# A change to a kernel

A Trainium2 kernel in Tile. Each change is traced through the code before it is run; then its result is given, and at the end why.

## The kernel

This version passes the check below. Parts that the changes do not touch are left out, as marked.

~~~python
import math
from contextlib import ExitStack
import concourse.bass as bass
import concourse.tile as tile
from concourse import mybir
from concourse._compat import with_exitstack
from concourse.masks import make_identity
F32 = mybir.dt.float32
I32 = mybir.dt.int32
AF = mybir.ActivationFunctionType
ALU = mybir.AluOpType
AX = mybir.AxisListType
PSUM = bass.MemoryType.PSUM
DRAM = bass.MemoryType.DRAM
P = 128
B, S, D = 4, 512, 512
T = B * S
NT = T // P
TB = S // P
DC = D // P
N = 64
KSET = 4
HEADS = 16
HD = D // HEADS
# ... lines 25 to 27 left out
HC = CAP - P
NT2 = 3 * E0 // 2
NSLOT = E0 * CAP
E1, I1 = 8, 352
NT4 = (2 * T + E1 * (P - 1)) // P
NS4 = NT4 * P
NROW = 9
NW = 3
WROW = 2 * DC * I1
GROUPS = [[0, 1, 2, 4], [5, 6, 8, 9], [10, 12, 13, 14], [3, 7, 11, 15]]
EARLY = 2
PLACE = {t: (g, j) for g, ts in enumerate(GROUPS) for j, t in enumerate(ts)}
EPS = 1e-5
BIG = 3.0e38
SENT = -3.3e38
HIT = 3.3e38
@with_exitstack
def flamingo_gated(
    ctx: ExitStack,
    tc: tile.TileContext,
    x, ctxs, kblk, vblk, itok, g_xattn, g_ffn,
# ... lines 49 to 52 left out
):
    nc = tc.nc
    V, A, G, PE = nc.vector, nc.scalar, nc.gpsimd, nc.tensor
    const = ctx.enter_context(tc.tile_pool(name="const", bufs=1))
    dram = ctx.enter_context(tc.tile_pool(name="dram", bufs=1, space=DRAM))
    sm = ctx.enter_context(tc.tile_pool(name="sm", bufs=2))
    work = ctx.enter_context(tc.tile_pool(name="work", bufs=2))
    ps_t = ctx.enter_context(tc.tile_pool(name="ps_t", bufs=2, space=PSUM))
    ps = ctx.enter_context(tc.tile_pool(name="ps", bufs=2, space=PSUM))
    h_dram = dram.tile([T, D + E0], F32, name="h_dram")
    y2_dram = dram.tile([2 * T + 3 * P, D], F32, name="y2_dram")
    tbl_dram = dram.tile([NSLOT, 1], F32, name="tbl_dram")
    h4_dram = dram.tile([T, D], F32, name="h4_dram")
    slot_dram = dram.tile([NS4, 2], F32, name="slot_dram")
    y4_dram = dram.tile([2 * T, D], F32, name="y4_dram")
    xs = []
    for t in range(NT):
        xt = const.tile([P, D], F32, name=f"x{t}")
        nc.sync.dma_start(out=xt, in_=x[t * P : (t + 1) * P, :])
        xs.append(xt)
        if t == 0:
            wq_sb = []
            for ec in range(DC):
                wq = work.tile([P, D], F32, name=f"wq{ec}", tag="row", bufs=NROW)
                nc.sync.dma_start(out=wq, in_=w_q[ec * P : (ec + 1) * P, :])
                wq_sb.append(wq)
            descT_sb = const.tile([P, DC, N], F32, name="descT_sb")
            nc.sync.dma_start(out=descT_sb, in_=descT)
            bq_sb = const.tile([P, DC], F32, name="bq_sb")
            nc.sync.dma_start(out=bq_sb, in_=b_q)
            itok_sb = const.tile([P, TB, KSET], I32, name="itok_sb")
            nc.sync.dma_start(out=itok_sb, in_=itok.rearrange("(s p) k -> p s k", p=P))
            gx = const.tile([P, 2], F32, name="gx")
            nc.sync.dma_start(out=gx, in_=g_xattn.partition_broadcast(P))
            gf = const.tile([P, 2], F32, name="gf")
            nc.sync.dma_start(out=gf, in_=g_ffn.partition_broadcast(P))
            ctx_sb = const.tile([N, B, D], F32, name="ctx_sb")
            nc.sync.dma_start(out=ctx_sb, in_=ctxs.rearrange("b n d -> n b d"))
            gate0_sb = const.tile([P, DC, E0], F32, name="gate0_sb")
            nc.sync.dma_start(out=gate0_sb, in_=gate0T)
            bias0_sb = const.tile([P, E0], F32, name="bias0_sb")
            nc.sync.dma_start(out=bias0_sb, in_=bias0.partition_broadcast(P))
            gate1_sb = const.tile([P, DC, E1], F32, name="gate1_sb")
# ... lines 96 to 98 left out
    ident = const.tile([P, P], F32, name="ident")
    make_identity(nc, ident)
    ones = const.tile([P, P], F32, name="ones")
    V.memset(ones, 1.0)
    tri = const.tile([P, P], F32, name="tri")
    G.affine_select(
        out=tri, in_=ones, compare_op=ALU.is_gt, fill=0.0, base=0,
        pattern=[[1, P]], channel_multiplier=-1,
    )
    inv_n = const.tile([N, P], F32, name="inv_n")
    V.memset(inv_n, 1.0 / N)
    iota_i = const.tile([P, N], I32, name="iota_i")
    G.iota(iota_i, pattern=[[1, N]], base=0, channel_multiplier=0)
    iota_f = const.tile([P, N], F32, name="iota_f")
    V.tensor_copy(iota_f, iota_i)
    tokid = const.tile([P, NT], I32, name="tokid")
    G.iota(tokid, pattern=[[P, NT]], base=0, channel_multiplier=1)
    tok1 = const.tile([P, NT], F32, name="tok1")
    V.tensor_scalar(tok1, tokid, 1.0, None, ALU.add)
    scope12 = ExitStack()
    sm12 = scope12.enter_context(tc.tile_pool(name="sm12", bufs=2))
    ci = sm12.tile([P, 2, E0], I32, name="ci", bufs=1)
# ... lines 121 to 124 left out
    negc = sm12.tile([P, 2, E0], F32, name="negc", bufs=1)
    V.tensor_scalar(negc, ci, -1.0, None, ALU.mult)
    V.tensor_scalar(negc[:, 0, :], negc[:, 0, :], float(NSLOT), None, ALU.add)
    par = sm12.tile([P, NT2 // 3, 3], F32, name="par", bufs=1)
# ... lines 129 to 131 left out
    dump_i = sm12.tile([P, NT2 // 3, 3], I32, name="dump_i", bufs=1)
    G.iota(dump_i, pattern=[[0, NT2 // 3], [P, 3]], base=2 * T, channel_multiplier=1)
    dump = sm12.tile([P, NT2 // 3, 3], F32, name="dump", bufs=1)
    V.tensor_copy(dump, dump_i)
    V.tensor_tensor(dump, dump, par, ALU.subtract)
    zero = work.tile([P, D], F32, name="zero", tag="row", bufs=NROW)
    V.memset(zero, 0.0)
    nc.sync.dma_start(out=tbl_dram.rearrange("(p c) o -> p (c o)", p=P), in_=zero[:, :NT2])
    for r in range(3):
        nc.sync.dma_start(out=y2_dram[2 * T + r * P : 2 * T + (r + 1) * P, :], in_=zero)
    for b in range(B):
        pmn = ps.tile([P, D], F32, name=f"pmn{b}", tag="o")
        PE.matmul(pmn, lhsT=inv_n, rhs=ctx_sb[:, b, :], start=True, stop=True)
        mean = work.tile([P, D], F32, name=f"mean{b}", tag="row", bufs=NROW)
        A.mul(mean, pmn, gx[:, 1:2])
# ... lines 147 to 149 left out
        t = b * TB + TB - 1
        nc.sync.dma_start(out=y2_dram[T + t * P + N : T + (t + 1) * P, :], in_=zero[N:, :])
    for t in [t for ts in GROUPS[EARLY:] for t in ts]:
        nc.sync.dma_start(out=y2_dram[t * P : (t + 1) * P, :], in_=zero)
    nc.sync.dma_start(out=slot_dram.rearrange("(t p) k -> p t k", p=P), in_=zero[:, : 2 * NT4])
    wbuf = [const.tile([P, WROW + 3 * D], F32, name=f"wbuf{w}") for w in range(NW)]
    itok_f = sm12.tile([P, TB, KSET], F32, name="itok_f", bufs=1)
    V.tensor_copy(itok_f, itok_sb)
    mask = sm12.tile([P, TB, N], F32, name="mask", bufs=1)
    for s in range(TB):
        V.tensor_scalar(mask[:, s, :], iota_f, itok_f[:, s, 0:1], None, ALU.is_equal)
        for k in range(1, KSET):
            V.scalar_tensor_tensor(
                mask[:, s, :], iota_f, itok_f[:, s, k : k + 1], mask[:, s, :], ALU.is_equal, ALU.max
            )
    negm = sm12.tile([P, TB, N], F32, name="negm", bufs=1)
    V.tensor_scalar(negm, mask, 1.0, BIG, ALU.subtract, ALU.mult)
    pm = ps.tile([P, DC, N], F32, name="pm", tag="g")
    for dc in range(DC):
# ... lines 169 to 173 left out
    mT = sm12.tile([P, DC, N], F32, name="mT", bufs=1)
    V.tensor_copy(mT, pm)
    pb = ps.tile([1, N], F32, name="pb", tag="u")
    for ec in range(DC):
        PE.matmul(
            pb, lhsT=bq_sb[:, ec : ec + 1], rhs=descT_sb[:, ec, :], start=(ec == 0), stop=(ec == DC - 1)
        )
    bq_desc = sm12.tile([1, N], F32, name="bq_desc", bufs=1)
    V.tensor_copy(bq_desc, pb)
    def rsqrt(a, n, tag):
        y = sm.tile([P, n], F32, name=f"rs_{tag}", tag=f"rs_{tag}")
        w = sm.tile([P, n], F32, name=f"rw_{tag}", tag=f"rw_{tag}")
        V.tensor_scalar(y.bitcast(I32), a.bitcast(I32), -0.5, 1597463007.0, ALU.mult, ALU.add)
        for _ in range(4):
            V.tensor_tensor(w, y, y, ALU.mult)
            V.scalar_tensor_tensor(w, w, -0.5, a, ALU.mult, ALU.mult)
            V.scalar_tensor_tensor(y, w, 1.5, y, ALU.add, ALU.mult)
        return y
    def exp_neg(e, a, n, tag):
        magic = 12582912.0
        c = sm.tile([P, n], F32, name=f"ec_{tag}", tag=f"ec_{tag}")
        m = sm.tile([P, n], F32, name=f"em_{tag}", tag=f"em_{tag}")
        q = sm.tile([P, n], F32, name=f"eq_{tag}", tag=f"eq_{tag}")
        V.tensor_scalar(c, a, -87.0, None, ALU.max)
        V.tensor_scalar(m, c, 1.4426950408889634, magic, ALU.mult, ALU.add)
        V.tensor_scalar(m, m, magic, None, ALU.subtract)
        V.scalar_tensor_tensor(c, m, -0.693359375, c, ALU.mult, ALU.add)
        V.scalar_tensor_tensor(c, m, 2.12194440e-4, c, ALU.mult, ALU.add)
        V.tensor_scalar(q, c, 1.0 / 5040.0, None, ALU.mult)
        for k in range(6, 0, -1):
            V.scalar_tensor_tensor(q, q, 1.0 / math.factorial(k), c, ALU.add, ALU.mult)
        V.tensor_scalar(c.bitcast(I32), m, 127.0, 8388608.0, ALU.add, ALU.mult)
        V.scalar_tensor_tensor(e, q, 1.0, c, ALU.add, ALU.mult)
    def ln_stats(tiles, tag):
        n = len(tiles)
        s6 = sm.tile([P, n, 6], F32, name=f"s6_{tag}", tag="s6")
        mv = sm.tile([P, n, 2], F32, name=f"mv_{tag}", tag="mv")
        for j, t in enumerate(tiles):
            V.bn_stats(s6[:, j, :], xs[t])
            V.bn_aggr(mv[:, j, :], s6[:, j, :])
        a = sm.tile([P, n], F32, name=f"va_{tag}", tag="va")
        V.tensor_scalar(a, mv[:, :, 1], EPS, None, ALU.add)
        return mv, rsqrt(a, n, "ln")
    def normalize(dst, t, mv, rstd, j):
        V.tensor_scalar(dst, xs[t], mv[:, j, 0:1], rstd[:, j : j + 1], ALU.subtract, ALU.mult)
    def transposed(dst, src, name, part=slice(0, P)):
        pt = ps_t.tile([P, DC, P], F32, name=name, tag="pt")
        for c in range(DC):
            PE.transpose(pt[:, c, :], src[:, c * P : (c + 1) * P], ident)
        A.copy(dst, pt[:, :, part])
    def top_picks(s, k, width, pad, tag, n=TB):
        v8 = sm.tile([P, n, 8], F32, name=f"v8_{tag}", tag=f"v8_{tag}")
        rep = sm.tile([P, n, 8], F32, name=f"rep_{tag}", tag=f"rep_{tag}")
        mr = sm.tile([P, n, width + pad], F32, name=f"mr_{tag}", tag=f"mr_{tag}")
# ... lines 228 to 238 left out
    def stage1(b):
        tiles = [b * TB + j for j in range(TB)]
        mv, rstd = ln_stats(tiles, f"a{b}")
        pss = ps.tile([P, TB, N], F32, name=f"pss{b}", tag="g")
        for j, t in enumerate(tiles):
            xn = work.tile([P, D], F32, name=f"xn{t}", tag="xn")
            normalize(xn, t, mv, rstd, j)
            xnT = work.tile([P, DC, P], F32, name=f"xnT{t}", tag="xnT", bufs=3)
# ... lines 247 to 250 left out
        s = sm12.tile([P, TB, N + 6], F32, name=f"s1_{b}", tag="s1")
# ... lines 252 to 254 left out
        d = sm12.tile([P, TB], F32, name=f"d1_{b}", tag="d1")
        V.tensor_tensor(d, v8[:, :, 1], v8[:, :, 0], ALU.subtract)
        e = sm12.tile([P, TB], F32, name=f"e1_{b}", tag="e1")
        exp_neg(e, d, TB, "a")
        w1 = sm12.tile([P, TB], F32, name=f"w1_{b}", tag="w1")
        V.tensor_scalar(w1, e, 1.0, None, ALU.add)
        V.reciprocal(w1, w1)
        w2 = sm12.tile([P, TB], F32, name=f"w2_{b}", tag="w2")
        V.tensor_tensor(w2, e, w1, ALU.mult)
        wa = sm12.tile([P, TB, N], F32, name=f"wa_{b}", tag="wa")
        wb = sm12.tile([P, TB, N], F32, name=f"wb_{b}", tag="wb", bufs=1)
# ... lines 266 to 274 left out
        pw = ps_t.tile([N, TB, P], F32, name=f"pw{b}", tag="pt")
        for j in range(TB):
            PE.transpose(pw[:, j, :], wa[:, j, :], ident)
        wT = work.tile([N, TB, P], F32, name=f"wT{b}", tag="xnT", bufs=3)
        A.copy(wT, pw)
        for j, t in enumerate(tiles):
            po = ps.tile([P, D], F32, name=f"po1_{t}", tag="o")
            PE.matmul(po, lhsT=wT[:, j, :], rhs=ctx_sb[:, b, :], start=True, stop=True)
            V.scalar_tensor_tensor(xs[t], po, gx[:, 0:1], xs[t], ALU.mult, ALU.add)
    lnT = [const.tile([P, DC, S], F32, name=f"lnT{g}") for g in range(B)]
    def cols(t):
        g, j = PLACE[t]
        return lnT[g][:, :, j * P : (j + 1) * P]
    cum = const.tile([P, E0], F32, name="cum")
    V.memset(cum, 0.0)
    def route2(b):
        tiles = [b * TB + j for j in range(TB)]
        n = TB * E0
        mv, rstd = ln_stats(tiles, f"b{b}")
        pl = ps.tile([P, TB, E0], F32, name=f"pl{b}", tag="g")
        hs = []
        for j, t in enumerate(tiles):
            h = work.tile([P, D + E0], F32, name=f"h{t}", tag="row", bufs=NROW)
# ... lines 298 to 305 left out
        lg = sm12.tile([P, n], F32, name=f"lg{b}", tag="lg")
        V.tensor_copy(lg, pl.rearrange("p j e -> p (j e)"))
        u = sm12.tile([P, n], F32, name=f"u{b}", tag="u2")
        w = sm12.tile([P, n], F32, name=f"w{b}", tag="w2_")
        z = sm12.tile([P, n], F32, name=f"z{b}", tag="z2")
# ... lines 311 to 323 left out
        sc = sm12.tile([P, TB, E0], F32, name=f"sc{b}", tag="sc")
        V.tensor_tensor(sc.rearrange("p j e -> p (j e)"), w, rs, ALU.mult)
        s = sm12.tile([P, TB, E0 + 2], F32, name=f"s2_{b}", tag="s2")
# ... lines 327 to 329 left out
        _, mr = top_picks(s, K0, E0, 2, "b")
        sel = sm12.tile([P, TB, E0], F32, name=f"sel{b}", tag="sel")
        V.tensor_scalar(sel, mr[:, :, :E0], HIT, None, ALU.is_equal)
        V.tensor_tensor(sc, sc, sel, ALU.mult)
        r = sm12.tile([P, TB], F32, name=f"r{b}", tag="r2")
# ... lines 335 to 340 left out
        pp = ps.tile([P, TB, E0], F32, name=f"pp{b}", tag="u")
# ... lines 342 to 345 left out
        pos = sm12.tile([P, TB, E0], F32, name=f"pos{b}", tag="pos")
        V.tensor_copy(pos, pp)
        key = sm12.tile([P, TB, E0], F32, name=f"key{b}", tag="key")
# ... lines 349 to 351 left out
        hf = sm12.tile([P, TB, E0], F32, name=f"hf{b}", tag="hf")
# ... lines 353 to 358 left out
        k8 = sm12.tile([P, TB, 8], F32, name=f"k8_{b}", tag="k8")
        for j in range(TB):
            V.max(out=k8[:, j, :], in_=key[:, j, :])
        addr8 = sm12.tile([P, TB, 8], I32, name=f"addr8_{b}", tag="addr8")
# ... lines 363 to 378 left out
    def load_w0(w, wgu_d, wd_d):
        wgu = wbuf[w % NW][:, : 2 * DC * I0].rearrange("p (c i) -> p c i", c=DC)
        wd = wbuf[w % NW][:, 2 * DC * I0 :][:, : I0 // P * D].rearrange("p (c d) -> p c d", d=D)
        nc.sync.dma_start(out=wgu, in_=wgu_d)
        nc.sync.dma_start(out=wd, in_=wd_d)
        return wgu, wd
    def shared0(g, wgu, wd):
        it = work.tile([P, I0 // P, S], F32, name=f"it0s_{g}", tag="it")
        for ic in range(I0 // P):
            pg = ps.tile([P, S], F32, name=f"pg0s_{g}_{ic}", tag="g")
            pu = ps.tile([P, S], F32, name=f"pu0s_{g}_{ic}", tag="u")
            for i0, p_ in ((0, pg), (I0, pu)):
                for c in range(DC):
                    PE.matmul(
                        p_, lhsT=wgu[:, c, i0 + ic * P : i0 + (ic + 1) * P], rhs=lnT[g][:, c, :],
                        start=(c == 0), stop=(c == DC - 1),
                    )
            sg = work.tile([P, 512], F32, name=f"sg0s_{g}_{ic}", tag="sg")
            A.activation(sg, pg, AF.Silu)
            V.tensor_tensor(it[:, ic, :], sg, pu, ALU.mult)
            V.tensor_scalar(it[:, ic, :], it[:, ic, :], LIMIT0, -LIMIT0, ALU.min, ALU.max)
        for j, t in enumerate(GROUPS[g]):
            po = ps.tile([P, D], F32, name=f"po0s_{t}", tag="o")
            for ic in range(I0 // P):
                PE.matmul(
                    po, lhsT=it[:, ic, j * P : (j + 1) * P], rhs=wd[:, ic, :],
                    start=(ic == 0), stop=(ic == I0 // P - 1),
                )
            V.scalar_tensor_tensor(xs[t], po, gf[:, 0:1], xs[t], ALU.mult, ALU.add)
# ... lines 408 to 412 left out
    tb = sm12.tile([P, NT2], F32, name="tb", bufs=1)
    nc.sync.dma_start(out=tb, in_=tbl_dram.rearrange("(p c) o -> p (c o)", p=P))
    get2 = const.tile([P, NT2], I32, name="get2")
# ... lines 416 to 419 left out
    put2 = const.tile([P, NT2], I32, name="put2")
    V.tensor_tensor(put2, dumpf, tb, ALU.add)
    weights, rows0, xbTs, sgs, its = {}, {}, {}, {}, {}
    def parts0(i):
        q, r = divmod(i, 3)
        if r == 1:
            return [(slice(0, HC), 2 * q), (slice(HC, P), 2 * q + 1)]
        return [(slice(0, P), 2 * q + r // 2)]
    def weights0(i):
        for _, e in parts0(i):
            if e not in weights:
                weights[e] = load_w0(1 + e, wgu0[e], wd0[e])
    def get0(i):
        rows0[i] = work.tile([P, D + E0], F32, name=f"xb{i}", tag="row", bufs=NROW)
        G.indirect_dma_start(
            out=rows0[i],
            out_offset=None,
            in_=h_dram[:, :],
            in_offset=bass.IndirectOffsetOnAxis(ap=get2[:, i : i + 1], axis=0),
            bounds_check=T - 1,
            oob_is_err=False,
        )
    def in0(i):
        xbTs[i] = work.tile([P, DC, P], F32, name=f"xbT{i}", tag="xnT", bufs=3)
        transposed(xbTs[i], rows0[i], f"ptb{i}")
    def up0(i):
        xbT, xb = xbTs.pop(i), rows0.pop(i)
        gu = ps.tile([P, 2 * I0], F32, name=f"gu{i}", tag="g")
# ... lines 448 to 453 left out
        sg = work.tile([P, 512], F32, name=f"sgb{i}", tag="sg")
# ... lines 455 to 460 left out
    def turn0(i):
        pt = ps.tile([P, I0 // P, P], F32, name=f"ptj{i}", tag="u")
        sg = sgs.pop(i)
        for ic in range(I0 // P):
            PE.transpose(pt[:, ic, :], sg[:, ic * P : (ic + 1) * P], ident)
        its[i] = work.tile([P, I0 // P, P], F32, name=f"itb{i}", tag="it")
        A.copy(its[i], pt)
    def down0(i):
        it = its.pop(i)
        po = ps.tile([P, D], F32, name=f"pob{i}", tag="o")
# ... lines 471 to 476 left out
        y = work.tile([P, D], F32, name=f"y{i}", tag="row", bufs=NROW)
# ... lines 478 to 496 left out
    by_hand.enter_context(tc.manual_schedule(engines={mybir.EngineType.PE, mybir.EngineType.DVE}))
# ... lines 498 to 515 left out
    c4 = ctx.enter_context(tc.tile_pool(name="c4", bufs=1))
    def views4(w):
        wgu = wbuf[w % NW][:, :WROW].rearrange("p (a c i) -> p a c i", a=2, c=DC)
        return wgu, wbuf[w % NW][:, WROW:].rearrange("p (c d) -> p c d", d=D)
    chunks = [(0, P), (P, P), (2 * P, I1 - 2 * P)]
    def load_shared4(u, w):
        wgu, wd = views4(w)
        nc.sync.dma_start(out=wgu[:, 0], in_=wsg1[u])
        nc.sync.dma_start(out=wgu[:, 1], in_=wsu1[u])
        wd_d = wsd1[u]
        nc.sync.dma_start(out=wd[:, 0:2, :], in_=wd_d[0 : 2 * P, :].rearrange("(c p) d -> p c d", p=P))
        nc.sync.dma_start(out=wd[: I1 - 2 * P, 2, :], in_=wd_d[2 * P :, :])
        if u == 0:
            nc.sync.dma_start(out=wd[I1 - 2 * P : I1 - 2 * P + 1, 2, :], in_=sdb1[None, :])
    W4 = 2 + E0
    s4 = c4.tile([P, NT, E1 + 6], F32, name="s4")
    v84 = c4.tile([P, NT, 8], F32, name="v84")
    mr4 = c4.tile([P, NT, E1 + 6], F32, name="mr4")
    rep4 = c4.tile([P, NT, 8], F32, name="rep4")
    G.memset(s4[:, :, E1:], SENT)
    G.memset(rep4, SENT)
    def fetch(t):
        g, _ = PLACE[t]
        terms = (0, T) if g >= EARLY else (T,)
        if g < EARLY:
            nc.sync.dma_start(out=xs[t], in_=y2_dram[t * P : (t + 1) * P, :])
        for r in terms:
            yk = work.tile([P, D], F32, name=f"yk{t}_{r}", tag="row", bufs=NROW)
            nc.sync.dma_start(out=yk, in_=y2_dram[r + t * P : r + (t + 1) * P, :])
            V.tensor_tensor(xs[t], xs[t], yk, ALU.add)
    def sums4(g):
        for t in GROUPS[g]:
            fetch(t)
    rows4n = {}
    def norm4(g):
        mv, rstd = ln_stats(GROUPS[g], f"d{g}")
        for j, t in enumerate(GROUPS[g]):
            rows4n[t] = work.tile([P, D], F32, name=f"xn4_{t}", tag="row", bufs=NROW)
            normalize(rows4n[t], t, mv, rstd, j)
            nc.sync.dma_start(out=h4_dram[t * P : (t + 1) * P, :], in_=rows4n[t])
    def turn_in4(g):
        for t in GROUPS[g]:
            transposed(cols(t), rows4n.pop(t), f"pt4_{t}")
    def logits4(g):
        pl = ps.tile([P, TB, E1], F32, name=f"pl4_{g}", tag="u")
        for j, t in enumerate(GROUPS[g]):
            for c in range(DC):
                PE.matmul(
                    pl[:, j, :], lhsT=cols(t)[:, c, :], rhs=gate1_sb[:, c, :],
                    start=(c == 0), stop=(c == DC - 1),
                )
        def take():
            q = slice(g * TB, (g + 1) * TB)
            V.tensor_copy(s4[:, q, :E1], pl)
            for j in range(g * TB, (g + 1) * TB):
                V.max(out=v84[:, j, :], in_=s4[:, j, :E1])
            V.tensor_copy(rep4[:, q, :2], v84[:, q, :2])
            for j in range(g * TB, (g + 1) * TB):
                V.match_replace(
                    out=mr4[:, j, :], in_to_replace=rep4[:, j, :], in_values=s4[:, j, :], imm_value=HIT
                )
        return take
    load_shared4(0, W4)
    cmask = c4.tile([P, N], F32, name="cmask")
    for h in range(2):
        G.affine_select(
            out=cmask[h * N : (h + 1) * N, :], in_=ones[h * N : (h + 1) * N, :N], compare_op=ALU.is_ge,
            fill=0.0, base=0, pattern=[[-1, N]], channel_multiplier=1,
        )
    cneg = c4.tile([P, N], F32, name="cneg")
    V.tensor_scalar(cneg, cmask, 1.0, 10000.0, ALU.subtract, ALU.mult)
    inv_sqrt_hd = 1.0 / math.sqrt(HD)
    def keys3(b):
        kb = c4.tile([P, DC, 4, N], F32, name=f"kb{b}", tag="kb", bufs=2)
        vb = c4.tile([P, HEADS // 2, 2, HD], F32, name=f"vb{b}", tag="vb", bufs=2)
        nc.sync.dma_start(out=kb, in_=kblk[b])
        nc.sync.dma_start(out=vb, in_=vblk[b])
        return kb, vb
    def stage3(pair):
        bs = (2 * pair, 2 * pair + 1)
        kbs, vbs = zip(*[keys3(b) for b in bs])
        last = [b * TB + TB - 1 for b in bs]
        mv, rstd = ln_stats(last, f"c{pair}")
        yield
        qs = []
        for j, t in enumerate(last):
            q = work.tile([P, D], F32, name=f"q{t}", tag="xn")
            normalize(q, t, mv, rstd, j)
            qs.append(q)
        yield
        qTs = []
        for q, t in zip(qs, last):
            qT = work.tile([P, DC, N], F32, name=f"qT{t}", tag="xnT", bufs=3)
            transposed(qT, q, f"ptq{t}", part=slice(P - N, P))
            qTs.append(qT)
        yield
        at = lnT[B - 1][:, 0:2, :].rearrange("p c (h k) -> p (c h) k", k=N)
        aT = lnT[B - 1][:, 2:4, :].rearrange("p c (r m) -> p (c r) m", m=P)
        pqs = []
        for half in range(2):
            pq = ps.tile([P, 8, N], F32, name=f"pq{pair}_{half}", tag="g")
            for j, b in enumerate(bs):
                for cc in range(2):
                    c = 2 * half + cc
                    PE.matmul(
                        pq[j * N : (j + 1) * N, 4 * cc : 4 * cc + 4, :],
                        lhsT=qTs[j][:, c, :], rhs=kbs[j][:, c, :, :], start=True, stop=True,
                    )
            pqs.append(pq)
        yield
        for half, pq in enumerate(pqs):
            V.scalar_tensor_tensor(
# ... lines 628 to 631 left out
        mx = sm.tile([P, HEADS], F32, name=f"mx{pair}", tag="mx")
# ... lines 633 to 640 left out
        for half in range(2):
            pt = ps_t.tile([P, 4, P], F32, name=f"pta{pair}_{half}", tag="pt")
# ... lines 643 to 647 left out
        for j, b in enumerate(bs):
            pa = ps.tile([P, D], F32, name=f"pa{b}", tag="o")
# ... lines 650 to 659 left out
    gb_sb = c4.tile([P, 2, 3], F32, name="gb_sb")
    ub_sb = c4.tile([P, 2, 3], F32, name="ub_sb")
    nc.sync.dma_start(out=gb_sb, in_=sgb1)
    nc.sync.dma_start(out=ub_sb, in_=sub1)
    def shared4(u, w, g):
        wgu, wd = views4(w)
        it = work.tile([P, 3, S], F32, name=f"it1_{u}_{g}", tag="it")
        extra = 1 if u == 0 else 0
        if extra:
            G.memset(it[I1 - 2 * P : I1 - 2 * P + 1, 2, :], 1.0)
        for ic, (i0, ni) in enumerate(chunks):
            pg = ps.tile([P, S], F32, name=f"pg1_{u}_{g}_{ic}", tag="g")
            pu = ps.tile([P, S], F32, name=f"pu1_{u}_{g}_{ic}", tag="u")
            for a, p_ in enumerate((pg, pu)):
                for c in range(DC):
                    PE.matmul(
                        p_[:ni, :], lhsT=wgu[:, a, c, i0 : i0 + ni], rhs=lnT[g][:, c, :],
                        start=(c == 0), stop=(c == DC - 1),
                    )
            yield
            sg = work.tile([P, S], F32, name=f"sg1_{u}_{g}_{ic}", tag="sg")
            A.activation(sg[:ni, :], pg[:ni, :], AF.Silu, bias=gb_sb[:ni, u, ic : ic + 1])
            V.scalar_tensor_tensor(
                it[:ni, ic, :], pu[:ni, :], ub_sb[:ni, u, ic : ic + 1], sg[:ni, :], ALU.add, ALU.mult
            )
            yield
        for j, t in enumerate(GROUPS[g]):
            po = ps.tile([P, D], F32, name=f"po1_{u}_{t}", tag="o")
            for ic, (_, ni) in enumerate(chunks):
                k = ni + (extra if ic == 2 else 0)
                PE.matmul(
                    po, lhsT=it[:k, ic, j * P : (j + 1) * P], rhs=wd[:k, ic, :],
                    start=(ic == 0), stop=(ic == 2),
                )
            V.scalar_tensor_tensor(xs[t], po, gf[:, 1:2], xs[t], ALU.mult, ALU.add)
            if u == 1:
                nc.sync.dma_start(out=out[t * P : (t + 1) * P, :], in_=xs[t])
            yield
    d0, d1, d2, d3 = dense = [shared4(0, W4, g) for g in range(B)]
    att0, att1 = [stage3(pair) for pair in range(2)]
    shared0(2, *ws0)
    sums4(0)
    norm4(0)
    shared0(3, *ws0)
    turn_in4(0)
    sums4(1)
    norm4(1)
    next(d0)
    next(d0)
    sums4(3)
    next(att0)
    next(att1)
    next(d0)
    turn_in4(1)
    next(d0)
    next(att0)
    next(att0)
    next(d0)
    next(att0)
    next(d0)
    next(att0)
    next(d0)
    next(d0)
    next(att1)
    next(att1)
    next(att0)
    next(d0)
    next(d0)
    next(att0)
    next(att1)
    sums4(2)
    next(d1)
    next(att0)
    next(att1)
    take0 = logits4(0)
    next(d1)
    take0()
    next(d1)
    next(att1)
    norm4(2)
    next(att1)
    next(d1)
    take1 = logits4(1)
    next(d1)
    turn_in4(2)
    take1()
    next(att1)
    next(d1)
    norm4(3)
    take2 = logits4(2)
    next(d1)
    take2()
    next(d1)
    turn_in4(3)
    next(d1)
    next(d1)
    take3 = logits4(3)
    next(d2)
    take3()
    next(d2)
    sel4 = c4.tile([P, NT, E1], F32, name="sel4")
    V.tensor_scalar(sel4, mr4[:, :, :E1], HIT, None, ALU.is_equal)
    next(d2)
    ptot = ps.tile([P, NT, E1], F32, name="ptot4", tag="u")
    PE.matmul(ptot, lhsT=ones, rhs=sel4, start=True, stop=True)
    pp4 = ps.tile([P, NT, E1], F32, name="pp4", tag="g")
    PE.matmul(pp4, lhsT=tri, rhs=sel4, start=True, stop=True)
    pos4 = c4.tile([P, NT + 1, E1], F32, name="pos4")
    V.memset(pos4[:, 0, :], 0.0)
    for t in range(NT):
        V.tensor_tensor(pos4[:, t + 1, :], pos4[:, t, :], ptot[:, t, :], ALU.add)
    total4 = pos4[:, NT, :]
    V.tensor_tensor(pos4[:, :NT, :], pos4[:, :NT, :], pp4, ALU.add)
    next(d2)
    plan = c4.tile([P, 2, E1], F32, name="plan")
    magic = 12582912.0
    ntl, first = plan[:, 0, :], plan[:, 1, :]
    V.tensor_scalar(ntl, total4, 1.0 / P, 0.5 - 1.0 / (2 * P), ALU.mult, ALU.add)
    V.tensor_scalar(ntl, ntl, magic, magic, ALU.add, ALU.subtract)
    V.memset(first, 0.0)
    for e in range(1, E1):
        V.tensor_tensor(first[:, e : e + 1], first[:, e - 1 : e], ntl[:, e - 1 : e], ALU.add)
    key4 = c4.tile([P, NT, E1], F32, name="key4")
    V.scalar_tensor_tensor(
        key4, first[:, None, :].to_broadcast([P, NT, E1]), float(P), pos4[:, :NT, :], ALU.mult, ALU.add
    )
    V.tensor_scalar(key4, key4, -1.0, float(NS4), ALU.mult, ALU.add)
    V.tensor_tensor(key4, key4, sel4, ALU.mult)
    k84 = c4.tile([P, NT, 8], F32, name="k84")
    for t in range(NT):
        V.max(out=k84[:, t, :], in_=key4[:, t, :])
    slot4 = c4.tile([P, NT, 2], I32, name="slot4")
    V.tensor_scalar(slot4, k84[:, :, 0:2], -1.0, float(NS4), ALU.mult, ALU.add)
    next(d2)
    next(d2)
    p4 = c4.tile([P, NT, E1], F32, name="p4")
    cw = c4.tile([P, NT, E1], F32, name="cw")
    V.tensor_tensor(cw, s4[:, :, :E1], v84[:, :, 0:1].to_broadcast([P, NT, E1]), ALU.subtract)
    exp_neg(p4.rearrange("p t e -> p (t e)"), cw.rearrange("p t e -> p (t e)"), NT * E1, "b")
    V.tensor_tensor(p4, p4, sel4, ALU.mult)
    r4 = c4.tile([P, NT, 1], F32, name="r4")
    V.tensor_reduce(r4[:, :, 0], p4, AX.X, ALU.add)
    V.reciprocal(r4, r4)
    V.tensor_scalar(r4, r4, gf[:, 1:2], None, ALU.mult)
    V.tensor_tensor(cw, p4, r4.to_broadcast([P, NT, E1]), ALU.mult)
    ent = c4.tile([P, NT, 2, 2], F32, name="ent")
    for g in range(B):
        for j, t in enumerate(GROUPS[g]):
            for k in range(2):
                G.tensor_scalar(
                    ent[:, g * TB + j, k, 0:1], tok1[:, t : t + 1], float(k * T), None, ALU.add
                )
    hit4 = p4
    for k in range(2):
        V.tensor_tensor(hit4, key4, k84[:, :, k : k + 1].to_broadcast([P, NT, E1]), ALU.is_equal)
        V.tensor_tensor(hit4, hit4, cw, ALU.mult)
        V.tensor_reduce(ent[:, :, k, 1], hit4, AX.X, ALU.add)
    for t in range(NT):
        for k in range(2):
            i = G.indirect_dma_start(
                out=slot_dram[:, :],
                out_offset=bass.IndirectOffsetOnAxis(ap=slot4[:, t, k : k + 1], axis=0),
                in_=ent[:, t, k, :],
                in_offset=None,
                bounds_check=NS4 - 1,
                oob_is_err=False,
            )
            tc.declare_no_dep(i.ins, group="slot4", reason="slots are distinct")
            tc.add_to_no_dep_group("slot4", i.ins)
    eid = c4.tile([P, NT4], F32, name="eid")
    same = c4.tile([P, NT4], F32, name="same")
    tile_f = c4.tile([P, NT4], F32, name="tile_f")
    tile_i = c4.tile([P, NT4], I32, name="tile_i")
    G.iota(tile_i, pattern=[[1, NT4]], base=0, channel_multiplier=0)
    V.tensor_copy(tile_f, tile_i)
    part_f = c4.tile([P, 1], F32, name="part_f")
    V.tensor_copy(part_f, tokid[:, 0:1])
    V.tensor_scalar(eid, tile_f, first[:, 1:2], None, ALU.is_ge)
    for e in range(2, E1):
        V.scalar_tensor_tensor(eid, tile_f, first[:, e : e + 1], eid, ALU.is_ge, ALU.add)
    V.memset(same, 0.0)
    V.tensor_tensor(same[:, NW:], eid[:, NW:], eid[:, : NT4 - NW], ALU.is_equal)
    V.tensor_scalar(eid, eid, float(P), part_f, ALU.mult, ALU.add)
    wrow = c4.tile([P, NT4], I32, name="wrow")
    V.scalar_tensor_tensor(wrow, same, float(4 * E1 * P), eid, ALU.mult, ALU.add)
    for _ in d2:
        pass
    for _ in range(6):
        next(d3)
    slots = c4.tile([P, NT4, 2], F32, name="slots")
    nc.sync.dma_start(out=slots, in_=slot_dram.rearrange("(t p) k -> p t k", p=P))
    gat4 = c4.tile([P, NT4], I32, name="gat4")
    put4 = c4.tile([P, NT4], I32, name="put4")
    gatf, putf = eid, same
    V.tensor_scalar(gatf, slots[:, :, 0], 1.0, 1.0, ALU.max, ALU.subtract)
    V.tensor_scalar(putf, gatf, float(T), -float(T), ALU.is_ge, ALU.mult)
    V.tensor_tensor(gat4, gatf, putf, ALU.add)
    V.tensor_scalar(putf, slots[:, :, 0], 0.0, float(4 * T), ALU.is_equal, ALU.mult)
    V.scalar_tensor_tensor(put4, slots[:, :, 0], -1.0, putf, ALU.add, ALU.add)
    for _ in d3:
        pass
    def gather(out_, src, idx, n):
        G.indirect_dma_start(
            out=out_,
            out_offset=None,
            in_=src[:, :],
            in_offset=bass.IndirectOffsetOnAxis(ap=idx, axis=0),
            bounds_check=n - 1,
            oob_is_err=False,
        )
    xrs, xrTs, sgs, its = {}, {}, {}, {}
    def weights4(i):
        wgu, wd = views4(W4 + 1 + i)
        gather(wgu.rearrange("p a c i -> p (a c i)"), wgu1, wrow[:, i : i + 1], E1 * P)
        gather(wd.rearrange("p c d -> p (c d)"), wd1, wrow[:, i : i + 1], E1 * P)
    def rows4(i):
        xrs[i] = work.tile([P, D], F32, name=f"xr{i}", tag="row", bufs=NROW)
        gather(xrs[i], h4_dram, gat4[:, i : i + 1], T)
    def in4(i):
        xrTs[i] = work.tile([P, DC, P], F32, name=f"xrT{i}", tag="xnT", bufs=3)
        transposed(xrTs[i], xrs.pop(i), f"ptr{i}")
    def up4(i):
        (wgu, _), xbT = views4(W4 + 1 + i), xrTs.pop(i)
        pg = ps.tile([P, I1], F32, name=f"pgr{i}", tag="g")
        pu = ps.tile([P, I1], F32, name=f"pur{i}", tag="u")
        for a, p_ in enumerate((pg, pu)):
            for c in range(DC):
                PE.matmul(p_, lhsT=xbT[:, c, :], rhs=wgu[:, a, c, :], start=(c == 0), stop=(c == DC - 1))
        sg = work.tile([P, 512], F32, name=f"sgr{i}", tag="sg")
        A.activation(sg[:, :I1], pg, AF.Silu)
        V.scalar_tensor_tensor(sg[:, :I1], pu, slots[:, i, 1:2], sg[:, :I1], ALU.mult, ALU.mult)
        sgs[i] = sg
    def turn4(i):
        pt = ps_t.tile([P, 3, P], F32, name=f"pti{i}", tag="pt")
        it = work.tile([P, 3, P], F32, name=f"itr{i}", tag="it")
        sg = sgs.pop(i)
        for ic, (i0, ni) in enumerate(chunks):
            PE.transpose(pt[:ni, ic, :], sg[:, i0 : i0 + ni], ident)
        A.copy(it[:, 0:2, :], pt[:, 0:2, :])
        A.copy(it[: I1 - 2 * P, 2, :], pt[: I1 - 2 * P, 2, :])
        its[i] = it
    def down4(i):
        (_, wd), it = views4(W4 + 1 + i), its.pop(i)
        po = ps.tile([P, D], F32, name=f"por{i}", tag="o")
        for ic, (i0, ni) in enumerate(chunks):
            PE.matmul(po, lhsT=it[:ni, ic, :], rhs=wd[:ni, ic, :], start=(ic == 0), stop=(ic == 2))
        yr = work.tile([P, D], F32, name=f"yr{i}", tag="row", bufs=NROW)
# ... lines 907 to 915 left out
        tc.declare_no_dep(d.ins, group="y4", reason="rows are distinct")
# ... lines 917 to 940 left out
    for t in [t for ts in GROUPS for t in ts]:
        for k in range(2):
            yr = work.tile([P, D], F32, name=f"y4_{t}_{k}", tag="row", bufs=NROW)
# ... lines 944 to 946 left out
        for _ in shared4(1, W4 + 1 + NT4, g):
# ... lines 948 to 950 left out
    def k_major(w):
        w = np.asarray(w)
        *lead, k, m = w.shape
        w = w.reshape(*lead, k // P, P, m)
        return np.ascontiguousarray(np.moveaxis(w, -3, -2))
    def t(w):
        return np.swapaxes(np.asarray(w), -1, -2)
    def halves(w):
        w = np.asarray(w)
        return np.moveaxis(w.reshape(w.shape[0], 2, I1), 1, 0)
    def beside(g, u):
        return np.concatenate([t(g), t(u)], axis=-1)
    def by_chunk(v):
        v = np.pad(np.asarray(v).reshape(2, I1), ((0, 0), (0, 3 * P - I1)))
        return np.ascontiguousarray(v.reshape(2, 3, P).transpose(2, 0, 1))
# ... lines 966 to 1006 left out
def kernel(**inputs):
# ... lines 1008 to 1011 left out
    for name, a in _host_layout(inputs).items():
        arrays[f"in_{name}_dram"] = a
        args.append(
            nc.dram_tensor(f"in_{name}_dram", a.shape, mybir.dt.from_np(a.dtype), kind="ExternalInput").ap()
        )
    args.append(nc.dram_tensor("out_0_dram", (T, D), F32, kind="ExternalOutput").ap())
# ... lines 1018 to 1022 left out
~~~

## The check

Each version is built for the chip and then run in the instruction-level simulator with its race detector on. The run must end, and the outputs must be finite and agree with the reference within bounds. A version can fail by a data race, a semaphore race, a deadlock, NaN or inf, wrong values, a read of memory that it has not written, or a refusal by the build. The simulator fills memory that was never written with NaN and refuses most reads of bytes that still belong to an earlier tile. Tile gives a tile its slot at its first write; tiles of one tag take their slots in the order in which the code first writes them, while other ready work may be reordered; a deadlock over slots is found when the kernel is built.

## Change 1, to the kernel above

~~~diff
--- before.py
+++ after.py
@@ -30,7 +30,7 @@
 NSLOT = E0 * CAP
 E1, I1 = 8, 352
 NT4 = (2 * T + E1 * (P - 1)) // P
-NS4 = NT4 * P
+NCOL4 = E1 * T // P
 NROW = 9
 NW = 3
 WROW = 2 * DC * I1
@@ -63,7 +63,7 @@
     y2_dram = dram.tile([2 * T + 3 * P, D], F32, name="y2_dram")
     tbl_dram = dram.tile([NSLOT, 1], F32, name="tbl_dram")
     h4_dram = dram.tile([T, D], F32, name="h4_dram")
-    slot_dram = dram.tile([NS4, 2], F32, name="slot_dram")
+    slot_dram = dram.tile([E1 * T, 2], F32, name="slot_dram")
     y4_dram = dram.tile([2 * T, D], F32, name="y4_dram")
     xs = []
     for t in range(NT):
@@ -151,7 +151,7 @@
         nc.sync.dma_start(out=y2_dram[T + t * P + N : T + (t + 1) * P, :], in_=zero[N:, :])
     for t in [t for ts in GROUPS[EARLY:] for t in ts]:
         nc.sync.dma_start(out=y2_dram[t * P : (t + 1) * P, :], in_=zero)
-    nc.sync.dma_start(out=slot_dram.rearrange("(t p) k -> p t k", p=P), in_=zero[:, : 2 * NT4])
+    nc.sync.dma_start(out=slot_dram.rearrange("(c p) k -> c (p k)", p=P), in_=zero[:, : 2 * P])
     wbuf = [const.tile([P, WROW + 3 * D], F32, name=f"wbuf{w}") for w in range(NW)]
     itok_f = sm12.tile([P, TB, KSET], F32, name="itok_f", bufs=1)
     V.tensor_copy(itok_f, itok_sb)
@@ -184,7 +184,7 @@
         y = sm.tile([P, n], F32, name=f"rs_{tag}", tag=f"rs_{tag}")
         w = sm.tile([P, n], F32, name=f"rw_{tag}", tag=f"rw_{tag}")
         V.tensor_scalar(y.bitcast(I32), a.bitcast(I32), -0.5, 1597463007.0, ALU.mult, ALU.add)
-        for _ in range(4):
+        for _ in range(3):
             V.tensor_tensor(w, y, y, ALU.mult)
             V.scalar_tensor_tensor(w, w, -0.5, a, ALU.mult, ALU.mult)
             V.scalar_tensor_tensor(y, w, 1.5, y, ALU.add, ALU.mult)
@@ -528,12 +528,27 @@
         if u == 0:
             nc.sync.dma_start(out=wd[I1 - 2 * P : I1 - 2 * P + 1, 2, :], in_=sdb1[None, :])
     W4 = 2 + E0
-    s4 = c4.tile([P, NT, E1 + 6], F32, name="s4")
-    v84 = c4.tile([P, NT, 8], F32, name="v84")
-    mr4 = c4.tile([P, NT, E1 + 6], F32, name="mr4")
-    rep4 = c4.tile([P, NT, 8], F32, name="rep4")
+    sm4 = ctx.enter_context(tc.tile_pool(name="sm4", bufs=2))
+    s4 = c4.tile([P, TB, E1 + 6], F32, name="s4")
+    v84 = c4.tile([P, TB, 8], F32, name="v84")
+    mr4 = c4.tile([P, TB, E1 + 6], F32, name="mr4")
+    rep4 = c4.tile([P, TB, 8], F32, name="rep4")
+    sel4 = c4.tile([P, TB, E1], F32, name="sel4")
     G.memset(s4[:, :, E1:], SENT)
     G.memset(rep4, SENT)
+    total4 = c4.tile([P, E1], F32, name="total4")
+    G.memset(total4, 0.0)
+    base_i = c4.tile([P, E1], I32, name="base_i")
+    G.iota(base_i, pattern=[[-T, E1]], base=E1 * T, channel_multiplier=0)
+    base4 = c4.tile([P, E1], F32, name="base4")
+    G.tensor_copy(base4, base_i)
+    ent = c4.tile([P, NT, 2, 2], F32, name="ent")
+    for g in range(B):
+        for j, t in enumerate(GROUPS[g]):
+            for k in range(2):
+                G.tensor_scalar(
+                    ent[:, g * TB + j, k, 0:1], tok1[:, t : t + 1], float(k * T), None, ALU.add
+                )
     def fetch(t):
         g, _ = PLACE[t]
         terms = (0, T) if g >= EARLY else (T,)
@@ -543,8 +558,8 @@
             yk = work.tile([P, D], F32, name=f"yk{t}_{r}", tag="row", bufs=NROW)
             nc.sync.dma_start(out=yk, in_=y2_dram[r + t * P : r + (t + 1) * P, :])
             V.tensor_tensor(xs[t], xs[t], yk, ALU.add)
-    def sums4(g):
-        for t in GROUPS[g]:
+    def sums4(g, part=slice(0, TB)):
+        for t in GROUPS[g][part]:
             fetch(t)
     rows4n = {}
     def norm4(g):
@@ -552,7 +567,7 @@
         for j, t in enumerate(GROUPS[g]):
             rows4n[t] = work.tile([P, D], F32, name=f"xn4_{t}", tag="row", bufs=NROW)
             normalize(rows4n[t], t, mv, rstd, j)
-            nc.sync.dma_start(out=h4_dram[t * P : (t + 1) * P, :], in_=rows4n[t])
+            G.dma_start(out=h4_dram[t * P : (t + 1) * P, :], in_=rows4n[t])
     def turn_in4(g):
         for t in GROUPS[g]:
             transposed(cols(t), rows4n.pop(t), f"pt4_{t}")
@@ -565,16 +580,62 @@
                     start=(c == 0), stop=(c == DC - 1),
                 )
         def take():
-            q = slice(g * TB, (g + 1) * TB)
-            V.tensor_copy(s4[:, q, :E1], pl)
-            for j in range(g * TB, (g + 1) * TB):
+            V.tensor_copy(s4[:, :, :E1], pl)
+            for j in range(TB):
                 V.max(out=v84[:, j, :], in_=s4[:, j, :E1])
-            V.tensor_copy(rep4[:, q, :2], v84[:, q, :2])
-            for j in range(g * TB, (g + 1) * TB):
+            V.tensor_copy(rep4[:, :, :2], v84[:, :, :2])
+            for j in range(TB):
                 V.match_replace(
                     out=mr4[:, j, :], in_to_replace=rep4[:, j, :], in_values=s4[:, j, :], imm_value=HIT
                 )
+            V.tensor_scalar(sel4, mr4[:, :, :E1], HIT, None, ALU.is_equal)
         return take
+    def places4(g):
+        pc = ps.tile([P, 2, TB, E1], F32, name=f"pc4_{g}", tag="u")
+        for k, w_ in enumerate((ones, tri)):
+            PE.matmul(pc[:, k], lhsT=w_, rhs=sel4, start=True, stop=True)
+        return pc[:, 0], pc[:, 1]
+    def route4(g, ptot, pp):
+        pos = sm4.tile([P, TB, E1], F32, name=f"pos4_{g}", tag="pos4")
+        for j in range(TB):
+            V.tensor_tensor(pos[:, j, :], total4, pp[:, j, :], ALU.add)
+            V.tensor_tensor(total4, total4, ptot[:, j, :], ALU.add)
+        key = sm4.tile([P, TB, E1], F32, name=f"key4_{g}", tag="key4")
+        V.scalar_tensor_tensor(
+            key, pos, -1.0, base4[:, None, :].to_broadcast([P, TB, E1]), ALU.mult, ALU.add
+        )
+        V.tensor_tensor(key, key, sel4, ALU.mult)
+        k8 = sm4.tile([P, TB, 8], F32, name=f"k84_{g}", tag="k84")
+        for j in range(TB):
+            V.max(out=k8[:, j, :], in_=key[:, j, :])
+        slot = sm4.tile([P, TB, 2], I32, name=f"slot4_{g}", tag="slot4")
+        V.tensor_scalar(slot, k8[:, :, 0:2], -1.0, float(E1 * T), ALU.mult, ALU.add)
+        p = sm4.tile([P, TB, E1], F32, name=f"p4_{g}", tag="p4")
+        a = sm4.tile([P, TB, E1], F32, name=f"a4_{g}", tag="a4")
+        V.tensor_tensor(a, s4[:, :, :E1], v84[:, :, 0:1].to_broadcast([P, TB, E1]), ALU.subtract)
+        exp_neg(p.rearrange("p t e -> p (t e)"), a.rearrange("p t e -> p (t e)"), TB * E1, "d")
+        V.tensor_tensor(p, p, sel4, ALU.mult)
+        r = sm4.tile([P, TB], F32, name=f"r4_{g}", tag="r4")
+        V.tensor_reduce(r, p, AX.X, ALU.add)
+        V.reciprocal(r, r)
+        V.tensor_scalar(r, r, gf[:, 1:2], None, ALU.mult)
+        V.tensor_tensor(p, p, r[:, :, None].to_broadcast([P, TB, E1]), ALU.mult)
+        for k in range(2):
+            V.tensor_tensor(a, key, k8[:, :, k : k + 1].to_broadcast([P, TB, E1]), ALU.is_equal)
+            V.tensor_tensor(a, a, p, ALU.mult)
+            V.tensor_reduce(ent[:, g * TB : (g + 1) * TB, k, 1], a, AX.X, ALU.add)
+        for j in range(TB):
+            for k in range(2):
+                i = G.indirect_dma_start(
+                    out=slot_dram[:, :],
+                    out_offset=bass.IndirectOffsetOnAxis(ap=slot[:, j, k : k + 1], axis=0),
+                    in_=ent[:, g * TB + j, k, :],
+                    in_offset=None,
+                    bounds_check=E1 * T - 1,
+                    oob_is_err=False,
+                )
+                tc.declare_no_dep(i.ins, group="slot4", reason="slots are distinct")
+                tc.add_to_no_dep_group("slot4", i.ins)
     load_shared4(0, W4)
     cmask = c4.tile([P, N], F32, name="cmask")
     for h in range(2):
@@ -594,20 +655,18 @@
     def stage3(pair):
         bs = (2 * pair, 2 * pair + 1)
         kbs, vbs = zip(*[keys3(b) for b in bs])
-        last = [b * TB + TB - 1 for b in bs]
-        mv, rstd = ln_stats(last, f"c{pair}")
-        yield
+        last = GROUPS[B - 1][2 * pair : 2 * pair + 2]
+        mv, rstd = stats3[0]
         qs = []
         for j, t in enumerate(last):
             q = work.tile([P, D], F32, name=f"q{t}", tag="xn")
-            normalize(q, t, mv, rstd, j)
+            normalize(q, t, mv, rstd, 2 * pair + j)
             qs.append(q)
         yield
-        qTs = []
-        for q, t in zip(qs, last):
-            qT = work.tile([P, DC, N], F32, name=f"qT{t}", tag="xnT", bufs=3)
+        qT2 = work.tile([P, 2, DC, N], F32, name=f"qT{pair}", tag="xnT", bufs=3)
+        qTs = [qT2[:, j] for j in range(2)]
+        for qT, q, t in zip(qTs, qs, last):
             transposed(qT, q, f"ptq{t}", part=slice(P - N, P))
-            qTs.append(qT)
         yield
         at = lnT[B - 1][:, 0:2, :].rearrange("p c (h k) -> p (c h) k", k=N)
         aT = lnT[B - 1][:, 2:4, :].rearrange("p c (r m) -> p (c r) m", m=P)
@@ -695,6 +754,7 @@
             if u == 1:
                 nc.sync.dma_start(out=out[t * P : (t + 1) * P, :], in_=xs[t])
             yield
+    stats3 = []
     d0, d1, d2, d3 = dense = [shared4(0, W4, g) for g in range(B)]
     att0, att1 = [stage3(pair) for pair in range(2)]
     shared0(2, *ws0)
@@ -706,71 +766,66 @@
     norm4(1)
     next(d0)
     next(d0)
-    sums4(3)
-    next(att0)
-    next(att1)
+    sums4(3, slice(0, 2))
     next(d0)
     turn_in4(1)
     next(d0)
-    next(att0)
-    next(att0)
+    sums4(3, slice(2, 4))
+    stats3.append(ln_stats(GROUPS[B - 1], "c"))
     next(d0)
     next(att0)
     next(d0)
-    next(att0)
-    next(d0)
-    next(d0)
-    next(att1)
-    next(att1)
-    next(att0)
-    next(d0)
-    next(d0)
+    for part in (0, 1, 2, 3):
+        next(d0)
+        if part < 2:
+            sums4(2, slice(2 * part, 2 * part + 2))
     next(att0)
     next(att1)
-    sums4(2)
+    take = logits4(0)
+    next(att0)
+    next(att1)
+    next(d1)
+    take()
+    next(att0)
+    next(d1)
+    norm4(2)
+    next(att0)
+    next(d1)
+    next(att0)
+    counts = places4(0)
+    next(att1)
     next(d1)
     next(att0)
     next(att1)
-    take0 = logits4(0)
+    route4(0, *counts)
+    take = logits4(1)
     next(d1)
-    take0()
+    take()
+    next(att1)
+    next(d1)
+    turn_in4(2)
+    counts = places4(1)
     next(d1)
     next(att1)
-    norm4(2)
-    next(att1)
-    next(d1)
-    take1 = logits4(1)
-    next(d1)
-    turn_in4(2)
-    take1()
     next(att1)
     next(d1)
     norm4(3)
-    take2 = logits4(2)
-    next(d1)
-    take2()
-    next(d1)
-    turn_in4(3)
     next(d1)
     next(d1)
-    take3 = logits4(3)
+    take = logits4(2)
+    route4(1, *counts)
+    take()
+    turn_in4(3)
+    counts = places4(2)
     next(d2)
-    take3()
+    take = logits4(3)
     next(d2)
-    sel4 = c4.tile([P, NT, E1], F32, name="sel4")
-    V.tensor_scalar(sel4, mr4[:, :, :E1], HIT, None, ALU.is_equal)
+    route4(2, *counts)
+    take()
     next(d2)
-    ptot = ps.tile([P, NT, E1], F32, name="ptot4", tag="u")
-    PE.matmul(ptot, lhsT=ones, rhs=sel4, start=True, stop=True)
-    pp4 = ps.tile([P, NT, E1], F32, name="pp4", tag="g")
-    PE.matmul(pp4, lhsT=tri, rhs=sel4, start=True, stop=True)
-    pos4 = c4.tile([P, NT + 1, E1], F32, name="pos4")
-    V.memset(pos4[:, 0, :], 0.0)
-    for t in range(NT):
-        V.tensor_tensor(pos4[:, t + 1, :], pos4[:, t, :], ptot[:, t, :], ALU.add)
-    total4 = pos4[:, NT, :]
-    V.tensor_tensor(pos4[:, :NT, :], pos4[:, :NT, :], pp4, ALU.add)
+    counts = places4(3)
     next(d2)
+    route4(3, *counts)
     plan = c4.tile([P, 2, E1], F32, name="plan")
     magic = 12582912.0
     ntl, first = plan[:, 0, :], plan[:, 1, :]
@@ -779,59 +834,14 @@
     V.memset(first, 0.0)
     for e in range(1, E1):
         V.tensor_tensor(first[:, e : e + 1], first[:, e - 1 : e], ntl[:, e - 1 : e], ALU.add)
-    key4 = c4.tile([P, NT, E1], F32, name="key4")
-    V.scalar_tensor_tensor(
-        key4, first[:, None, :].to_broadcast([P, NT, E1]), float(P), pos4[:, :NT, :], ALU.mult, ALU.add
-    )
-    V.tensor_scalar(key4, key4, -1.0, float(NS4), ALU.mult, ALU.add)
-    V.tensor_tensor(key4, key4, sel4, ALU.mult)
-    k84 = c4.tile([P, NT, 8], F32, name="k84")
-    for t in range(NT):
-        V.max(out=k84[:, t, :], in_=key4[:, t, :])
-    slot4 = c4.tile([P, NT, 2], I32, name="slot4")
-    V.tensor_scalar(slot4, k84[:, :, 0:2], -1.0, float(NS4), ALU.mult, ALU.add)
-    next(d2)
-    next(d2)
-    p4 = c4.tile([P, NT, E1], F32, name="p4")
-    cw = c4.tile([P, NT, E1], F32, name="cw")
-    V.tensor_tensor(cw, s4[:, :, :E1], v84[:, :, 0:1].to_broadcast([P, NT, E1]), ALU.subtract)
-    exp_neg(p4.rearrange("p t e -> p (t e)"), cw.rearrange("p t e -> p (t e)"), NT * E1, "b")
-    V.tensor_tensor(p4, p4, sel4, ALU.mult)
-    r4 = c4.tile([P, NT, 1], F32, name="r4")
-    V.tensor_reduce(r4[:, :, 0], p4, AX.X, ALU.add)
-    V.reciprocal(r4, r4)
-    V.tensor_scalar(r4, r4, gf[:, 1:2], None, ALU.mult)
-    V.tensor_tensor(cw, p4, r4.to_broadcast([P, NT, E1]), ALU.mult)
-    ent = c4.tile([P, NT, 2, 2], F32, name="ent")
-    for g in range(B):
-        for j, t in enumerate(GROUPS[g]):
-            for k in range(2):
-                G.tensor_scalar(
-                    ent[:, g * TB + j, k, 0:1], tok1[:, t : t + 1], float(k * T), None, ALU.add
-                )
-    hit4 = p4
-    for k in range(2):
-        V.tensor_tensor(hit4, key4, k84[:, :, k : k + 1].to_broadcast([P, NT, E1]), ALU.is_equal)
-        V.tensor_tensor(hit4, hit4, cw, ALU.mult)
-        V.tensor_reduce(ent[:, :, k, 1], hit4, AX.X, ALU.add)
-    for t in range(NT):
-        for k in range(2):
-            i = G.indirect_dma_start(
-                out=slot_dram[:, :],
-                out_offset=bass.IndirectOffsetOnAxis(ap=slot4[:, t, k : k + 1], axis=0),
-                in_=ent[:, t, k, :],
-                in_offset=None,
-                bounds_check=NS4 - 1,
-                oob_is_err=False,
-            )
-            tc.declare_no_dep(i.ins, group="slot4", reason="slots are distinct")
-            tc.add_to_no_dep_group("slot4", i.ins)
     eid = c4.tile([P, NT4], F32, name="eid")
     same = c4.tile([P, NT4], F32, name="same")
     tile_f = c4.tile([P, NT4], F32, name="tile_f")
+    tile_c = c4.tile([P, NT4], F32, name="tile_c")
     tile_i = c4.tile([P, NT4], I32, name="tile_i")
     G.iota(tile_i, pattern=[[1, NT4]], base=0, channel_multiplier=0)
     V.tensor_copy(tile_f, tile_i)
+    V.tensor_copy(tile_c, tile_i)
     part_f = c4.tile([P, 1], F32, name="part_f")
     V.tensor_copy(part_f, tokid[:, 0:1])
     V.tensor_scalar(eid, tile_f, first[:, 1:2], None, ALU.is_ge)
@@ -842,20 +852,32 @@
     V.tensor_scalar(eid, eid, float(P), part_f, ALU.mult, ALU.add)
     wrow = c4.tile([P, NT4], I32, name="wrow")
     V.scalar_tensor_tensor(wrow, same, float(4 * E1 * P), eid, ALU.mult, ALU.add)
+    V.tensor_scalar(ntl, ntl, -1.0, float(T // P), ALU.mult, ALU.add)
+    column, more = tile_f, same
+    for e in range(1, E1):
+        V.tensor_scalar(more, tile_c, first[:, e : e + 1], ntl[:, e - 1 : e], ALU.is_ge, ALU.mult)
+        V.tensor_tensor(column, column, more, ALU.add)
+    pick4 = c4.tile([P, NT4], F32, name="pick4")
+    V.tensor_scalar(pick4, column, part_f, None, ALU.is_equal)
     for _ in d2:
         pass
     for _ in range(6):
         next(d3)
-    slots = c4.tile([P, NT4, 2], F32, name="slots")
-    nc.sync.dma_start(out=slots, in_=slot_dram.rearrange("(t p) k -> p t k", p=P))
+    tab4 = c4.tile([P, P, 2], F32, name="tab4")
+    nc.sync.dma_start(out=tab4, in_=slot_dram.rearrange("(c p) k -> c p k", p=P))
+    pslot = ps.tile([P, 2, NT4], F32, name="pslot", tag="u")
+    for k in range(2):
+        PE.matmul(pslot[:, k, :], lhsT=tab4[:, :, k], rhs=pick4, start=True, stop=True)
+    slots = c4.tile([P, 2, NT4], F32, name="slots")
+    V.tensor_copy(slots, pslot)
     gat4 = c4.tile([P, NT4], I32, name="gat4")
     put4 = c4.tile([P, NT4], I32, name="put4")
     gatf, putf = eid, same
-    V.tensor_scalar(gatf, slots[:, :, 0], 1.0, 1.0, ALU.max, ALU.subtract)
+    V.tensor_scalar(gatf, slots[:, 0, :], 1.0, 1.0, ALU.max, ALU.subtract)
     V.tensor_scalar(putf, gatf, float(T), -float(T), ALU.is_ge, ALU.mult)
     V.tensor_tensor(gat4, gatf, putf, ALU.add)
-    V.tensor_scalar(putf, slots[:, :, 0], 0.0, float(4 * T), ALU.is_equal, ALU.mult)
-    V.scalar_tensor_tensor(put4, slots[:, :, 0], -1.0, putf, ALU.add, ALU.add)
+    V.tensor_scalar(putf, slots[:, 0, :], 0.0, float(4 * T), ALU.is_equal, ALU.mult)
+    V.scalar_tensor_tensor(put4, slots[:, 0, :], -1.0, putf, ALU.add, ALU.add)
     for _ in d3:
         pass
     def gather(out_, src, idx, n):
@@ -887,7 +909,7 @@
                 PE.matmul(p_, lhsT=xbT[:, c, :], rhs=wgu[:, a, c, :], start=(c == 0), stop=(c == DC - 1))
         sg = work.tile([P, 512], F32, name=f"sgr{i}", tag="sg")
         A.activation(sg[:, :I1], pg, AF.Silu)
-        V.scalar_tensor_tensor(sg[:, :I1], pu, slots[:, i, 1:2], sg[:, :I1], ALU.mult, ALU.mult)
+        V.scalar_tensor_tensor(sg[:, :I1], pu, slots[:, 1, i : i + 1], sg[:, :I1], ALU.mult, ALU.mult)
         sgs[i] = sg
     def turn4(i):
         pt = ps_t.tile([P, 3, P], F32, name=f"pti{i}", tag="pt")
~~~

### Trace

1. Diff in order.
- `NS4` goes, `NCOL4` = 8*2048/128 = 128 comes; `slot_dram` is [16384, 2]; its zero fill has a new view.
- `rsqrt` runs 3 rounds.
- `s4`, `v84`, `mr4`, `rep4`, `sel4` hold 4 tiles, not 16; new `total4`, `base4`, pool `sm4`; `ent` is made earlier.
- `sums4` takes a part; `h4_dram` is stored from `G`.
- `take` adds `sel4`; new `places4` (tag "u") and `route4`.
- `stage3` drops the stats yield, reads `stats3[0]`, and packs both qT into one "xnT" tile.
- The `next(...)` order is rewritten.
- `tile_c`, `column`, `pick4`, `tab4`, `pslot` replace the direct `slots` load; `slots` becomes [P, 2, NT4].

2. Zero fill. "(c p) k -> c (p k)" gives [128, 256], and the source `zero[:, : 2 * P]` is [128, 256]. All 16384 rows are written, so unscattered rows read back as 0.

3. `rsqrt`. The bit-trick start is within about 3.5%. Each round gives roughly 1.5e²: 1.8e-3, 4.8e-6, then about 4e-11, below fp32 rounding. The fourth round was surplus.

4. Slot arithmetic. `base_i` is 16384 - 2048e. `pos` is `total4 + pp[:, j]`, with `tri` nonzero only for column > partition, so it is an exclusive count; `total4` is added after its use. `key` = (8-e)*2048 - pos; for e=7, pos=2047 it is 1, still above the unselected 0. `slot` = 16384 - key = 2048e + pos, exact in fp32 and inside `bounds_check`. Experts occupy disjoint ranges, so no index repeats across the no-dep scatters.

5. Can a single-buffered `s4`, `v84` or `sel4` be overwritten before `route4` reads it? The trace order is take(0), places4(0), route4(0), take(1), places4(1), logits4(2), route4(1), take(2), places4(2), logits4(3), route4(2), take(3), places4(3), route4(3). Each `take()` follows the previous `route4`. The pads `s4[:, :, E1:]` and `rep4[:, :, 2:]` are never touched by `take`, so the six SENT entries still match the six pads.

6. `places4`. `pc[:, k]` for k=0,1 are disjoint 32-column ranges of one bank, both `start=True`. The second clears bits, not data, and nothing accumulates afterwards. `route4` reads one PSUM operand per instruction. The GpSimd additions (`memset`, `iota`, `tensor_copy`, `tensor_scalar`) touch SBUF only.

7. Generator counts. `shared4` yields 6 + 4 = 10 times. New d0: 2+1+1+1+1+4 = 10. New d1: 1 before `take()`, 2, 3 around `norm4(2)`, 4 before `route4(0)`, 5, 6, 7 after places4(1), 8, then 9 and 10 after `norm4(3)`: 10. d2 gets 4 and then a for loop. The old order gives att0 and att1 8 steps each; one yield went, so 7 are due. New att0: 1, then 2, 3, 4, 5, 6, 7. New att1: 1, 2, 3 after places4(0), 4 beside att0's seventh, 5, 6, 7. No StopIteration appears. Parts of stage3 are left out, but the difference of one is visible.

8. Tag "u", two slots, PE and DVE in written order. The writes are pl0, pu0, pu1, pc0, pl1, pu2, pc1, pl2, pc2, then d2's pu0, pl3, d2's pu1, pc3. Tightest is pl3: pc2 is unread, but d2's pu0 is read by the following `next(d2)` on DVE, which needs only earlier matmuls and an ACT Silu. d2's pu1 comes after route4(2) and take(3), which free pc2 and pl3. pl2 is placed while pc1 is unread; the other slot's pu2 was read at d1's sixth step. No cycle.

9. Tag "g". att0's step 3 fills both slots with pq, then d1's mm0 wants one. It is freed by the scores in att0's step 4. DVE has only `take()` before that, whose pl0 precedes on PE. att1's step 3 wants the slot of d1's pg1, freed by the Silu of d1's step 4 on ACT, which waits on nothing later on PE: its `sg` slot is free. Then att1's step 4 frees both before d1's mm2.

10. Scratch `at`/`aT` in `lnT[3]`: att1's first step past pq (its fourth) follows att0's seventh and last, so the aliasing order is kept. `turn_in4(3)` comes after att1's seventh.

11. `stats3`. `ln_stats(GROUPS[B - 1], "c")` runs after both halves of `sums4(3)` and before att0's first step. GROUPS[3] = [3, 7, 11, 15] is the old `last`, and column `2 * pair + j` matches. att1's first step reads it before `norm4(2)` makes new "mv"/"rs_ln" tiles. qT2 is 2*4*64 = 512 floats, the same size as other "xnT" tiles.

12. Rows. `norm4(2)` holds four "row" tiles until `turn_in4(2)`, with `norm4(3)` after that; `sums4(2)` precedes `norm4(2)`. The nine slots suffice. The `G.dma_start` store has equal dtypes, and the later gather of `h4_dram` is tracked by Tile.

13. Column map. ntl becomes 16 - ntl; for tile i of expert e, `column` = i + sum over e'<e of (16 - ntl) = i - first[e] + 16e, right for slots starting at 2048e. Does modifying `tile_f` in place hurt? The comparisons use `tile_c`, and `eid` was made earlier. `more` reuses `same` after `wrow` reads it. Tail tiles: first[7] may be as low as 16, so i = 38 gives column 134; no partition matches and the slot reads 0, which the put/get code treats as empty.

14. `pslot[p, i]` = sum over c of tab4[c, p, k] * pick4[c, i], a one-hot sum of fp32 values. `tab4` reads fully written DRAM after the zero fill and all 32 scatters. The views and the renamed `slots[:, 1, i : i + 1]` and `slots[:, 0, :]` agree. down4 is partly left out; its reads cannot be checked.

15. Space. c4 drops the 16-tile buffers, about 6.7 KB; the new ones plus `sm4` and tag "d" come to about 5 KB. It shrinks.

16. Weighing. No fault was found. The riskiest new access is the reuse of `sel4`/`s4` across groups, closed by each `route4` preceding the next `take()`; next is pl3's slot, closed by `next(d2)` before `route4(2)`. What remains is the left-out text and builder behaviour. The forecast is that it passes.

Verdict before the run: it passes the check (chance of passing: 84 in 100).

### Result

The version passed the check.

## Why change 1 passed

A near version deadlocked:

~~~text
DeadlockException: Deadlock detected!
Tile it1_0_3_5062 (needed by I-5063, InstMemset from kernel.py::729) is waiting for a slot of tag 'it' of pool 'work' (bufs=2); all of that tag's slots are held by it1_0_1_4265, it1_0_2_4769.
Tile pp4_0_4389 (needed by I-4390, InstMatmult from kernel.py::597) is waiting for a slot of tag 'g' of pool 'ps' (bufs=2); all of that tag's slots are held by pq1_0_4377, pq1_1_4382.
If the tiles on a line above must be live at the same time, raise bufs= for their tag or give some of them another tag.
  line 1041, in kernel: with tile.TileContext(nc) as tc:
~~~

From that version to this one:

~~~diff
--- before.py
+++ after.py
@@ -592,9 +592,8 @@
         return take
     def places4(g):
-        ptot = ps.tile([P, TB, E1], F32, name=f"ptot{g}", tag="u")
-        PE.matmul(ptot, lhsT=ones, rhs=sel4, start=True, stop=True)
-        pp = ps.tile([P, TB, E1], F32, name=f"pp4_{g}", tag="g")
-        PE.matmul(pp, lhsT=tri, rhs=sel4, start=True, stop=True)
-        return ptot, pp
+        pc = ps.tile([P, 2, TB, E1], F32, name=f"pc4_{g}", tag="u")
+        for k, w_ in enumerate((ones, tri)):
+            PE.matmul(pc[:, k], lhsT=w_, rhs=sel4, start=True, stop=True)
+        return pc[:, 0], pc[:, 1]
     def route4(g, ptot, pp):
         pos = sm4.tile([P, TB, E1], F32, name=f"pos4_{g}", tag="pos4")
@@ -794,33 +793,33 @@
     next(d1)
     next(att0)
+    counts = places4(0)
     next(att1)
-    counts = places4(0)
     next(d1)
     next(att0)
+    next(att1)
     route4(0, *counts)
     take = logits4(1)
     next(d1)
+    take()
     next(att1)
-    take()
     next(d1)
     turn_in4(2)
-    next(att1)
     counts = places4(1)
     next(d1)
     next(att1)
+    next(att1)
     next(d1)
-    next(att1)
-    take = logits4(2)
     norm4(3)
     next(d1)
     next(d1)
+    take = logits4(2)
     route4(1, *counts)
+    take()
     turn_in4(3)
-    take()
     counts = places4(2)
     next(d2)
     take = logits4(3)
+    next(d2)
     route4(2, *counts)
-    next(d2)
     take()
     next(d2)
~~~

The easiest place to break is `places4(0)` beside att1's third step, which allocates `pq1_0` and `pq1_1` in both slots of tag "g". PE and DVE follow written order under `tc.manual_schedule`.

In the near version `places4` put `pp` in "g" and stood after that step. `pp4_0` waited for a slot that att1's fourth step frees on DVE, but `route4(0, *counts)`, which reads `pp4_0`, stood earlier on DVE. That closes the cycle in the second wait line of the message. The `it1_0_3` wait is likely downstream.

Here `pc = ps.tile([P, 2, TB, E1], F32, name=f"pc4_{g}", tag="u")` keeps the counts out of "g". `pc4_0` takes the "u" slot freed by d1's first chunk. `pq1_0` and `pq1_1` wait at most for d1's second `pg`, freed by its Silu, and att1's fourth step now precedes `route4(0, *counts)`.

Either the tag or att1's fourth step ahead of `route4(0)` breaks that cycle. With `pp` left in "g" under the new order, `pq1_1` could take `pq1_0`'s slot, freed by att1's fourth step before `route4(0)` (not run). The rule comes from the message and the code's order.

On a chip. No chip run of this version is shown, and a pass in the simulator leaves that open.

The trace in hindsight. The forecast was right. Steps 8 and 9 decided it: the "u" sequence, and "g" carrying only `pq` and dense tiles, each freed by DVE or ACT work that waits for nothing later on PE.

Step 15 is false: "about 6.7 KB" is 6,112 bytes per partition of old c4 buffers, and "about 5 KB" is 4,408 bytes; the shrinkage stands.

Step 16 calls `next(d2)` before `route4(2)` what closes pl3's slot. Either order works, since `route4(2)` needs only pc2 and itself frees a slot (not run). It also misses the "g" collision as the main risk, though step 9 clears it.

Steps 7 and 10 relied partly on left-out lines of stage3; the pass settles the yield count and slot doubts.

To carry over: when a PSUM tile is inserted into a hand-ordered PE/DVE interleaving, list for its tag who holds both slots at that point, and check that at least one holder's freeing read comes on its engine before any read that waits for the new tile.
